# A change to a kernel

A Trainium2 kernel in raw Bass. Each change is traced through the code before it is run; then its result is given, and at the end why.

## The inputs

From the reference program:

~~~python
kernel_name = 'mk_adaln_d2_jaxref_r8_20d611'
~~~

The reference program's inputs, by name, type and shape:

~~~text
L0_attn_x: float32 [8, 256, 256]
L0_attn_Wq: float32 [256, 256]
L0_attn_Wk: float32 [256, 64]
L0_attn_Wv: float32 [256, 64]
L0_attn_Wo: float32 [256, 256]
L0_ffn_W1: float32 [1024, 256]
L0_ffn_W2: float32 [256, 1024]
L0_ffn_W3: float32 [1024, 256]
L0_c: float32 [8, 256]
L0_wmod: float32 [256, 1536]
L1_attn_Wq: float32 [256, 2048]
L1_attn_bq: float32 [2048]
L1_attn_Wk: float32 [256, 128]
L1_attn_bk: float32 [128]
L1_attn_Wv: float32 [256, 128]
L1_attn_bv: float32 [128]
L1_attn_Wo: float32 [2048, 256]
L1_attn_bo: float32 [256]
L1_ffn_gate_w: float32 [16, 256]
L1_ffn_w13: float32 [16, 352, 256]
L1_ffn_w2: float32 [16, 256, 176]
L1_ffn_sw13: float32 [704, 256]
L1_ffn_sw2: float32 [256, 352]
L1_c: float32 [8, 256]
L1_wmod: float32 [256, 1536]
~~~

## The kernel

This version passes the check below. Parts that the changes do not touch are left out, as marked.

~~~python
from contextlib import ExitStack
import concourse.bass as bass
from concourse import mybir
import numpy as np
F32 = mybir.dt.float32
F32R = mybir.dt.float32r
BF16 = mybir.dt.bfloat16
ALU = mybir.AluOpType
ACT = mybir.ActivationFunctionType
AX = mybir.AxisListType
P = 128
NB = 8
T = 256
D = 256
KC = D // P
TT = T // P
KV = 8
REP = 4
DH = 8
HID = 1024
HT = HID // P
EXP = 16
# ... lines 23 to 26 left out
MT = (MOE + P - 1) // P
HEADS1 = 16
# ... lines 29 to 32 left out
EARLY = 8
BF16_ONE = 0x3f80
NC = EXP + 1
C_ID, C_HAD, C_MASK, C_COS, C_SIN = 0, P, 2 * P, 3 * P, 3 * P + T
C_ONES = C_SIN + T
C_ALL = C_ONES + 1
S_Q = C_ALL
S_K = S_Q + REP * 2 * P
S_ALL = S_K + 2 * 2 * P
# ... lines 42 to 76 left out
def spread(ap, axis, n):
    shape = list(ap.shape)
    shape[axis] = n
    return ap.to_broadcast(shape)
def wait(eng, sem, b, per, n):
    v = b * per + n
    if isinstance(v, int) and v <= 0:
        return
    eng.wait_ge(sem, v)
# ... lines 86 to 93 stand in the diff
    def __call__(self, eng, ins, hold=True):
# ... lines 95 to 101 stand in the diff
    with ctx:
        def sb(name, shape, dt=F32):
            return ctx.enter_context(nc.sbuf_tensor(name, shape, dt))
        def sem(name):
            return ctx.enter_context(nc.semaphore(name))
        XA = sb("residual", [P, NB * TT, D])
        IDT = sb("ident", [P, P])
        ident = IDT[:, :]
        WK1 = sb("wk1", [P, KC, P])
        WV1 = sb("wv1", [P, KC, P])
        BC1 = sb("bias_kv1", [P, 2])
        WO1 = sb("wo1_summed", [P, D])
        BO1 = sb("bo1", [P, D])
        GW = sb("gate_w", [P, KC, EXP])
        CT = sb("cond_T", [P, 2, KC, NB])
        CS = sb("cond_silu", [P, 2, KC, NB])
        MODC = sb("mod_cols", [P, 2, NB, 8])
        MB_ = [sb("mod_b_attn", [P, 4]), sb("mod_b_ffn", [P, 4])]
        GB_ = [sb("gate_b_attn", [P, D]), sb("gate_b_ffn", [P, D])]
        IDB = sb("ident_bf16", [P, P], BF16)
# ... lines 122 to 143 left out
        TW = 4 * P + D
        SETUP = aliased("setup_area", [P, EARLY * 2 * TW])
        WHI_A = sb("moe_high_a", [P, EARLY, TW], F32R)
        RAW_A = aliased("moe_raw_a", [P, EARLY, TW])
        WLO_A = sb("moe_low_a", [P, EARLY, TW], F32R)
        WMOD = SETUP[:, 0:6144].rearrange("p (l k n) -> p l k n", l=2, k=KC)
        WO1RAW = SETUP[:, 0:4096].rearrange("p (h d) -> p h d", h=HEADS1)
        W2RAW = SETUP[:, 6144:8192].rearrange("p (a d) -> p a d", a=HT)
        W2PING = SETUP[:, 8192:10240].rearrange("p (a d) -> p a d", a=HT)
        SELQK = SETUP[:, 10240:10240 + S_ALL - S_Q]
# ... lines 154 to 156 left out
        CON = s0("constants", [P, C_ALL])
# ... lines 158 to 160 left out
        mask_b = s0("mask_bf16", [P, P], BF16)
        SELQ = s0("sel_q", [P, REP, 2, P], F32R)
        SELK = s0("sel_k", [P, 2, 2, P], F32R)
        WQ = s0("wq", [P, KC, 2, D])
        WK = s0("wk", [P, KC, 2, 64])
        WV = s0("wv", [P, KC, 64])
        WO = s0("wo", [P, KC, D])
        W13H = s0("w13_high", [P, KC, 2, HID], F32R)
        W13RAW = aliased("w13_raw", [P, KC, 2, HID])
        W13L = s0("w13_low", [P, KC, 2, HID], F32R)
        W2HI = s0("w2_hadamard_high", [P, HT, D], F32R)
# ... lines 172 to 178 left out
        VA = s0("v_aug", [P, TT, KV, 32])
# ... lines 180 to 182 left out
        PR = [s0("probs0", [P, 6 * T]), s0("probs1", [P, 6 * T])]
        MODR = PR[0][0:NB, :]
        GR = PR[1][0:NB, 0:2 * D].rearrange("b (s d) -> b s d", s=2)
        GT = PR[1][0:NB, 2 * D:4 * D].rearrange("b (s d) -> b s d", s=2)
        OS = s0("ctx_raw", [P, KV, T])
        W2F = OS
# ... lines 189 to 192 left out
        LATE = MT - EARLY
        LOTS = [0, 1, 3, 6, 10, 14, LATE]
# ... lines 195 to 197 left out
        SELC = sb("sel_expert", [3 * NC, MT * P], BF16)
# ... lines 199 to 217 left out
        def moe_tile(j, k, h, rows):
            hi, lo, n = (WHI_A, WLO_A, j) if j < EARLY else (WHI_B, WLO_B, j - EARLY)
            at = (2 * h + k) * P
# ... lines 221 to 224 left out
        PS = ctx.enter_context(nc.psum_tensor("psum", [P, 8, 512], F32))
        SPA = PS[:, 0:2, :].rearrange("p b n -> p (b n)")
        SPB = PS[:, 2, :]
        ring = [PS[:, i, :] for i in range(4)]
        OP = PS[:, 4, :]
# ... lines 230 to 235 stand in the diff
        B_NMT = ring[3]
        B_OT = (ring[1], ring[2], ring[3], OP)
        B_XNT, B_CTXT, B_WO = ring[0], ring[1], ring[2]
        CB = OP
        GUP1 = [PS[:, 5, :], PS[:, 6, :], PS[:, 3, :]]
        def bank1(j):
            last = MT - 1
# ... lines 243 to 258 stand in the diff
                "gate_in", "mv", "rstd", "xn", "xnT", "hT", "hT_split", "x_done")}
        L = [dict(attn=names(0, "a"), ffn=names(0, "f")), dict(attn=names(1, "a"), ffn=names(1, "f"))]
        s = {n: sem(n) for n in (
# ... lines 262 to 266 left out
            "gu1_ps", "cb_ps", "tanh1", "act1", "gated1", "hid1", "high1", "low1", "down1_used", "ffn1_read",
# ... lines 268 to 275 stand in the diff
        def xtile(b, tt):
            if isinstance(b, int):
                return XA[:, b * TT + tt, :]
# ... lines 279 to 307 left out
        def late_at(ia, jf, j):
# ... lines 309 to 311 left out
            if isinstance(jf, int) and jf == 0:
                n = 8 + j
            return n if n is not None and n < LATE else None
# ... lines 315 to 348 stand in the diff
                src = gate_rows[layer, b:b + 1, side, :] if isinstance(b, int) else \
                    gate_rows[layer, bass.ds(b, 1), side, :]
                sp.dma_start(GB_[side][:, :], spread(src, 0, P)).then_inc(n["gate_in"], 16)
            def turn0(ia, jf, nxt):
                if jf is not None:
# ... lines 354 to 359 stand in the diff
                            row = 3 * DH + hl
# ... lines 361 to 366 stand in the diff
                if prev is not None:
# ... lines 368 to 370 left out
            def store(b):
                wait(sp, L[1]["ffn"]["x_done"], b, 1, 1)
# ... lines 373 to 375 left out
            sp.wait_ge(L[0]["attn"]["x_done"], NB)
            sp.wait_ge(L[0]["ffn"]["x_done"], NB)
            for n, lot in enumerate(ld_late):
# ... lines 379 to 385 stand in the diff
        @block.gpsimd
        def _(po):
            n_ = [0]
            def step(ins):
                n_[0] += 1
# ... lines 391 to 397 stand in the diff
                st = norm_steps[layer, which]
                st.start(b)
                wait(po, m["mv"], b, 1, 1)
                wait(po, m["xn"], b, 1, 0)
                stand(po, turns["pool"])
                st(po, po.tensor_scalar(VE[side][:, :], MV[side][:, :, 1], EPS, None, ALU.add))
                po.tensor_tensor(RS[side][:, :], VE[side][:, :], HALF[:, :], ALU.pow).then_inc(m["rstd"], 1)
            def low_tile(j, b, per, high, low):
                i, _ = slot(j, per)
                wait(po, s[high], b, per, j + 1)
# ... lines 408 to 425 stand in the diff
                hi, raw, lo = (w[:, b, :] if isinstance(b, int) else
                               w[:, bass.ds(b, 1), :].rearrange("p a n -> p (a n)") for w in (WHI_A, RAW_A, WLO_A))
                if isinstance(b, int) and b == 0:
                    po.wait_ge(ld_early, 16)
                po.tensor_copy(hi, raw).then_inc(early_done, 1)
                wait(po, early_done, b, 2, 1)
                stand(po, turns["pool"])
                po.tensor_tensor(lo, raw, hi.bitcast(F32), ALU.subtract).then_inc(early_done, 1)
            def turn0(ia, jf, nxt):
# ... lines 435 to 437 left out
                if jf is not None:
                    norm(0, "ffn", jf)
                if ia is not None:
                    if isinstance(ia, int) and ia == 0:
# ... lines 442 to 448 stand in the diff
                        pb = PR[g % 2][:, 4 * T:6 * T].rearrange("p (r t) -> p r t", r=REP)
                        for n, pr in enumerate((pa, pb)):
                            wait(po, s["exp_done"], ia, 2 * KV, 2 * g + n + 1)
                            stand(po, turns["pool"])
                            po.affine_select(out=pr, in_=pr, compare_op=ALU.is_ge, fill=0.0, base=0,
                                             pattern=[[0, REP], [1, P]], channel_multiplier=-1).then_inc(s["masked"], 1)
                        if g in POOL0_CTX:
                            tile(POOL0_CTX[g])
                        if g == 4 and nxt is not None:
                            norm(0, "attn", nxt)
                    tile(7)
# ... lines 460 to 465 stand in the diff
                for j in range(MT - 1):
# ... lines 467 to 473 left out
                    if n is not None:
                        po.wait_ge(late_high, n + 1)
                        po.tensor_tensor(WLO_B[:, n, :], RAW_B[:, n, :], WHI_B[:, n, :].bitcast(F32), ALU.subtract)\
                            .then_inc(late_done, 1)
                if jf is not None:
                    low_tile(MT - 1, jf, MT, "high1", "low1")
# ... lines 480 to 490 stand in the diff
                nc.scalar.activation(HFH[:, :, :], HTT[1][:, :, :], ACT.Copy).then_inc(m["hT_split"], 1)
            def tanh0(b, j):
                wait(act, s["gu0_ps"], b, HT, j + 1)
                i, before = slot(j, HT)
                wait(act, s["low0"], b, HT, before + 1)
                nc.scalar.activation(HB[i][:, :], GUP[j % 2][:, 0:T], ACT.Tanh, scale=0.5).then_inc(s["tanh0"], 1)
            def high_tile(j, b, per, hid, used, high):
                wait(act, s[hid], b, per, j + 1)
                i, before = slot(j, per)
                wait(act, s[used], b, per, before + 1)
                nc.scalar.activation(HH[i][:, :], HB[i][:, :], ACT.Copy).then_inc(s[high], 1)
            def modulate(layer, which, b, bank):
                side = 0 if which == "attn" else 1
                m = L[layer][which]
                wait(act, mod_cols_in[layer][side], b, 1, 1)
                wait(act, m["xnT"], b, 1, 1)
                if which == "ffn":
                    wait(act, m["hT_split"], b, 2, 0)
                for k in range(KC):
                    ins = nc.scalar.activation(HTT[side][:, k, :], bank[:, k * T:(k + 1) * T], ACT.Identity,
                                               scale=MB_[side][:, 2 + k:3 + k], bias=MB_[side][:, k:k + 1])
                ins.then_inc(m["hT"], 1)
# ... lines 513 to 521 left out
            def turn0(ia, jf, nxt):
# ... lines 523 to 529 left out
                def evac_qst(m):
                    wait(act, s["qst_ps"], b, 4, m + 1)
                    half = slice(0, 2) if m % 2 == 0 else slice(2, 4)
                    nc.scalar.activation(QST[:, m // 2, half, :].rearrange("p r t -> p (r t)"), B_QST[m],
                                         ACT.Copy).then_inc(s["qst_act"], 1)
                def evac_nmT(c):
                    wait(act, s["nmT_ps"], b, 2, c + 1)
                    wait(act, rows_in[c], b, 32, 0)
                    nc.scalar.activation(NMT[:, c, :], B_NMT[0:32, 0:T], ACT.Copy).then_inc(s["nmT_done"], 1)
# ... lines 539 to 548 left out
                    split_hT(0, jf)
# ... lines 550 to 555 stand in the diff
                    high(0)
# ... lines 557 to 565 left out
                    if isinstance(b, int) and b == 0:
                        act.wait_ge(gates_stored, 32)
                        act.wait_ge(consts_ready, 1)
# ... lines 569 to 577 left out
                    if nxt is not None:
                        modulate(0, "attn", nxt, B_XNT)
                    tanh(7)
# ... lines 581 to 586 stand in the diff
                else:
                    tanh(0)
                    for j in range(1, HT):
# ... lines 590 to 596 stand in the diff
            def tanh1(b, j):
# ... lines 598 to 602 left out
            def chain(what, b):
# ... lines 604 to 607 left out
                if what == "kv":
                    wait(act, s["kv1_ps"], b, 1, 1)
                    nc.scalar.activation(KT1, ring[1][:, 0:T], ACT.Identity, bias=BC1[:, 0:1]).then_inc(s["kv1_done"], 1)
                    nc.scalar.activation(VT1, ring[1][:, T:2 * T], ACT.Identity, bias=BC1[:, 1:2]).then_inc(s["kv1_done"], 1)
                if what == "v":
                    wait(act, s["v1T_ps"], b, 1, 1)
                    nc.scalar.activation(V1.rearrange("p i d -> p (i d)"), ring[2][:, 0:T], ACT.Copy).then_inc(s["v1_done"], 1)
# ... lines 615 to 619 left out
                if what == "probsT":
                    wait(act, s["pT1_ps"], b, 1, 1)
                    nc.scalar.activation(PT1[:, :, :].rearrange("p i t -> p (i t)"), ring[2], ACT.Copy).then_inc(s["pT1_done"], 1)
                if what == "ctx":
                    wait(act, s["o1_ps"], b, 1, 1)
                    nc.scalar.activation(OT1, ring[1][:, 0:T], ACT.Copy).then_inc(s["o1_done"], 1)
# ... lines 626 to 630 left out
            def turn1(ia, jf, prev):
                if jf is not None:
# ... lines 633 to 635 left out
                    nc.scalar.activation(CTT[:, :], ring[0].bitcast(BF16)[0:3 * NC, 0:T], ACT.Copy).then_inc(s["cT_done"], 1)
                    tanh1(jf, 0)
                for j in range(MT - 1):
# ... lines 639 to 641 left out
                    if ia is not None:
# ... lines 643 to 649 stand in the diff
                        wait(act, s["gu1_ps"], jf, MT, MT)
# ... lines 651 to 655 left out
        def _(dve):
            n_ = [0]
            def step(ins):
# ... lines 659 to 677 stand in the diff
                st = norm_steps[layer, which]
                st.start(b)
                if not (layer == 0 and which == "attn" and isinstance(b, int) and b == 0):
                    shifts(layer, which, b)
                if which == "ffn":
                    wait(dve, L[layer]["attn"]["x_done"], b, 1, 1)
                elif layer == 1:
                    wait(dve, L[0]["ffn"]["x_done"], b, 1, 1)
                stand(dve, turns["dve"])
                for tt in range(TT):
                    ins = dve.bn_stats(ST[side][:, tt, :], xtile(b, tt))
                st(dve, ins)
                stand(dve, turns["dve"])
                dve.bn_aggr(MV[side][:, 0, :], ST[side][:, 0, :])
                dve.bn_aggr(MV[side][:, 1, :], ST[side][:, 1, :]).then_inc(m["mv"], 1)
            def norm(layer, which, b):
                side = 0 if which == "attn" else 1
                m = L[layer][which]
                wait(dve, m["mv"], b, 1, 1)
                wait(dve, m["rstd"], b, 1, 1)
                wait(dve, m["xnT"], b, 1, 0)
                for tt in range(TT):
                    ins = dve.tensor_scalar(XN[side][:, tt, :], xtile(b, tt), MV[side][:, tt, 0:1],
                                            RS[side][:, tt:tt + 1], ALU.subtract, ALU.mult)
                ins.then_inc(m["xn"], 1)
# ... lines 703 to 713 left out
            def residual(layer, which, b, ps, Y, st, filled, per, read, bias=None):
                m = L[layer][which]
                g = spread(GB_[0 if which == "attn" else 1][:, :].rearrange("p (a d) -> p a d", a=1), 1, TT)
                wait(dve, s[filled], b, per, per)
                wait(dve, m["gate_in"], b, 16, 16)
                src = ps.rearrange("p (t d) -> p t d", t=TT)
                if bias is not None:
                    dve.tensor_tensor(Y, src, spread(bias[:, :].rearrange("p (a d) -> p a d", a=1), 1, TT),
                                      ALU.add).then_inc(s[read], 1)
                    wait(dve, s[read], b, 1, 1)
                    st(dve, dve.tensor_tensor(Y, Y, g, ALU.mult))
                else:
# ... lines 726 to 743 stand in the diff
                    ins = dve.tensor_scalar(mc[:, a, 1, :, :], mt[:, a, 1, :, :], 1.0, None, ALU.add)
                ins.then_inc(modc_ready, 1)
# ... lines 746 to 751 stand in the diff
                if l == 1:
                    dve.wait_ge(gates_stored, 16)
# ... lines 754 to 759 stand in the diff
                o = dst.rearrange("p (n s h) d -> p n s (h d)", s=2, h=h)
                dve.tensor_tensor(o[:, :, 0, :], v[:, :, 0, :], v[:, :, 1, :], ALU.add)
                ins = dve.tensor_tensor(o[:, :, 1, :], v[:, :, 0, :], v[:, :, 1, :], ALU.subtract)
                if h < 4:
# ... lines 764 to 769 stand in the diff
                rows, n = (P if c < 2 else 64), {2: 1, 0: 2, 1: 3}[c]
# ... lines 771 to 779 left out
                dve.tensor_tensor(QR[0:rows, c, :], RT[0:rows, 0, :], RT[0:rows, 1, :], ALU.add).then_inc(s["qk_rot"], 1)
# ... lines 781 to 795 left out
            def turn0(ia, jf, nxt):
# ... lines 797 to 818 left out
                if ia is not None:
# ... lines 820 to 826 left out
                        low_hT(0, jf)
# ... lines 828 to 833 stand in the diff
                                residual0(prev)
                        if g == KV - 1:
                            split_maxima(1)
# ... lines 837 to 843 stand in the diff
                        wait(dve, s["oT_ps"], b, 4, n + 1)
                        v = B_OT[n].rearrange("p (g r e) -> p g r e", g=4, r=REP)
# ... lines 846 to 853 left out
                    for g in range(KV):
# ... lines 855 to 859 left out
                        if g in DVE0_CTX:
# ... lines 861 to 867 stand in the diff
                    contexts(2)
                    contexts(3)
                    tile(7)
                    if nxt is not None:
                        if prev is not None:
                            wait(dve, L[0]["ffn"]["x_done"], prev, 1, 1)
# ... lines 874 to 884 left out
            a1 = Steps(ch["dve_a1"], 3)
            r1 = Steps(ch["dve_r1"], 14)
# ... lines 887 to 980 left out
        def _(pe):
            mm = nc.tensor.matmul
            def xnT(layer, which, b, bank):
                side = 0 if which == "attn" else 1
                m = L[layer][which]
                wait(pe, m["xn"], b, 1, 1)
                for k in range(KC):
                    for tt in range(TT):
                        ins = nc.tensor.transpose(bank[:, k * T + tt * P:k * T + (tt + 1) * P],
                                                  XN[side][:, tt, k * P:(k + 1) * P], ident)
                ins.then_inc(m["xnT"], 1)
            def product3(out, terms, low_ready=None):
                first = True
                for mi, wi in ((0, 0), (0, 1), (1, 0)):
                    if mi == 1 and low_ready is not None:
                        low_ready()
                    for n, (w, m) in enumerate(terms):
                        last = mi == 1 and n == len(terms) - 1
# ... lines 999 to 1034 stand in the diff
                    wait(pe, L[0]["ffn"]["hT_split"], b, 2, 1)
                    low = lambda: wait(pe, L[0]["ffn"]["hT_split"], b, 2, 2)
                else:
                    low = None
                wait(pe, s["hid0"], b, HT, j - 1)
# ... lines 1040 to 1043 left out
                ins.then_inc(s["gu0_ps"], 1)
            def down(b, j, low, used, read, per, W):
# ... lines 1046 to 1051 stand in the diff
                                 start=(j == 0 and tt == 0 and n == 0), stop=(j == per - 1 and n == 2),
                                 skip_group_check=True)
# ... lines 1054 to 1060 left out
            def proj_k(b):
                wait(pe, L[0]["attn"]["hT"], b, 1, 1)
                for h in range(2):
                    for k in range(KC):
                        ins = mm(B_K[0:64, h * T:(h + 1) * T], WK[:, k, h, :], HTT[0][:, k, :],
# ... lines 1066 to 1071 stand in the diff
                                 start=(k == 0), stop=(k == KC - 1))
                ins.then_inc(s["v_ps"], 1)
            def turn0(ia, jf, nxt):
# ... lines 1075 to 1077 left out
                def parts(n):
                    if jf is not None:
# ... lines 1080 to 1091 stand in the diff
                                     start=(hl == 0), stop=(hl == 1))
# ... lines 1093 to 1106 left out
                    if jf is not None:
                        wait(pe, s["hid0"], jf, HT, 0)
# ... lines 1109 to 1144 left out
                    def maxT(c):
# ... lines 1146 to 1151 left out
                        for tt in range(TT):
                            ins = nc.tensor.transpose(B_NMT[0:32, tt * P:(tt + 1) * P],
                                                      NMS[:, tt, c, :, :, :].rearrange("p h g r -> p (h g r)").bitcast(F32), ident)
                        ins.then_inc(s["nmT_ps"], 1)
# ... lines 1156 to 1161 stand in the diff
                            q_stack(3)
# ... lines 1163 to 1212 left out
                    if nxt is not None:
                        if jf is not None:
                            wait(pe, s["hid0"], jf, HT, HT - 1)
                        proj_k(nxt)
                    wait(pe, s["ctx_done"], b, 4, 4)
                    for k in range(KC):
                        for tt in range(TT):
                            ins = nc.tensor.transpose(B_CTXT[:, k * T + tt * P:k * T + (tt + 1) * P],
                                                      CX[:, tt, k * P:(k + 1) * P], ident)
# ... lines 1222 to 1227 stand in the diff
                            ins = mm(B_WO[:, tt * D:(tt + 1) * D], CXT[:, k, tt * P:(tt + 1) * P], WO[:, k, :],
                                     start=(k == 0), stop=(k == KC - 1))
                    ins.then_inc(s["wo_ps"], 1)
                else:
                    down0(prev, HT - 2)
                    down0(prev, HT - 1)
                    wait(pe, s["hid0"], jf, HT, 0)
# ... lines 1235 to 1314 left out
            def turn1(ia, jf, prev):
# ... lines 1316 to 1331 left out
                for j in range(MT - 1):
                    if jf is not None:
# ... lines 1334 to 1336 left out
                            down1(jf, j - 1)
# ... lines 1338 to 1346 stand in the diff
def kernel(**inputs):
# ... lines 1348 to 1395 left out
~~~

## The check

Each version is built for the chip and then run in the instruction-level simulator with its race detector on. The run must end, and the outputs must be finite and agree with the reference within bounds. A version can fail by a data race, a semaphore race, a deadlock, NaN or inf, wrong values, a read of memory that it has not written, or a refusal by the build. The simulator fills memory that was never written with NaN and refuses most reads of bytes that still belong to an earlier tile.

## Change 1, to the kernel above

~~~diff
--- before.py
+++ after.py
@@ -86,8 +86,8 @@
 def stand(eng, turns):
     eng.sem_inc(turns, 1)
 class Steps:
-    def __init__(self, sem, per):
-        self.sem, self.per, self.b, self.n = sem, per, 0, 0
+    def __init__(self, sem, per, base=0):
+        self.sem, self.per, self.base, self.b, self.n = sem, per, base, 0, 0
     def start(self, b):
         assert self.n in (0, self.per), (self.sem.name if hasattr(self.sem, "name") else "", self.n, self.per)
         self.b, self.n = b, 0
@@ -95,7 +95,7 @@
         ins.then_inc(self.sem, 1)
         self.n += 1
         if hold:
-            eng.wait_ge(self.sem, self.b * self.per + self.n)
+            eng.wait_ge(self.sem, self.base + self.b * self.per + self.n)
 def adaln_two_layers(nc, x, consts, selrows, cT, wmod, wq, wk, wv, wo, w13, w2, wk1, wv1, bcol1, wo1, bo1,
                      gate, moe, gate_rows, out):
     ctx = ExitStack()
@@ -230,6 +230,8 @@
         GUP = [PS[:, 5, :], PS[:, 6, :]]
         FO = PS[:, 7, :]
         CTX = [OP, ring[3]]
+        B_MOD = [(ring[0], ring[1], ring[2]), (GUP[0], GUP[1], FO)]
+        B_MODT = [ring[3], GUP[0]]
         B_Q, B_K, B_V = (ring[0], OP), GUP[0], ring[3]
         B_KST, B_QST = ring[1], (ring[3], ring[0], ring[3], ring[3])
         B_MAX = (ring[1], ring[0], ring[2], OP)
@@ -243,16 +245,17 @@
             if j == last:
                 return GUP1[1], j - 2
             return GUP1[j % 3], (j - 3 if j >= 3 else {0: last - 3, 1: last, 2: last - 1}[j] - MT)
-        (ld_x, ld_consts, ld_w0, ld_w13, ld_w2, ld_mod, ld_wo1, ld_l1, ld_early, ld_sel) = (
+        ld_mod1, ld_selqk = sem("ld_mod1"), sem("ld_sel_qk")
+        (ld_x, ld_consts, ld_w0, ld_w13, ld_w2, ld_mod, ld_wo1, ld_rest, ld_early) = (
             sem(n) for n in ("ld_x", "ld_constants", "ld_attn0", "ld_w13", "ld_w2raw", "ld_mod", "ld_wo1raw",
-                             "ld_attn1", "ld_moe_early", "ld_sel"))
+                             "ld_rest", "ld_moe_early"))
         ld_late = [sem(f"ld_moe_late{i}") for i in range(len(LOTS) - 1)]
         gates_stored, out_stored = sem("gates_stored"), sem("out_stored")
         dve_setup, pool_setup, act_setup = sem("dve_setup"), sem("pool_setup"), sem("act_setup")
         (cs_ready, mod_ps, mod_sb, modT_ps, modc_ready, gr_ready, w2_ps, w2_ping, w2_done, w2_split, w13_split,
-         wo1_done, consts_ready, late_high, late_done, early_done) = (sem(n) for n in (
+         wo1_done, wo1_ps, consts_ready, late_high, late_done, early_done) = (sem(n) for n in (
             "cond_ready", "mod_in_psum", "mod_in_sbuf", "modT_in_psum", "mod_cols_ready", "gate_rows_ready",
-            "w2_in_psum", "w2_evacuated", "w2_ready", "w2_split", "w13_split", "wo1_ready", "consts_ready",
+            "w2_in_psum", "w2_evacuated", "w2_ready", "w2_split", "w13_split", "wo1_ready", "wo1_in_psum", "consts_ready",
             "late_high", "late_done", "early_done"))
         def names(layer, which):
             return {n: sem(f"{n}_{layer}{which}") for n in (
@@ -268,8 +271,7 @@
             "kv1_ps", "kv1_done", "v1T_ps", "v1_done", "s1_ps", "nmb1", "exp1", "p1_norm", "pT1_ps", "pT1_done",
             "o1_ps", "o1_done", "wo1_ps", "wo1_read",
             "lg_ps", "lmax", "lexp", "csplit", "cT_ps", "cT_done")}
-        ch = {k: sem("steps_" + k) for k in ("dve_a0", "dve_f0", "dve_a1", "dve_r1", "dve_n0a", "dve_n0f",
-                                             "dve_n1a", "dve_n1f", "pool_0a", "pool_0f", "pool_1a", "pool_1f")}
+        ch = {k: sem("steps_" + k) for k in ("dve_a0", "dve_f0", "dve_a1", "dve_r1", "dve_na", "dve_nf", "pool_a", "pool_f")}
         rows_in = [sem(f"rows_in{c}") for c in range(2)]
         mod_cols_in = [[sem(f"mod_cols_in_{l}{w}") for w in "af"] for l in range(2)]
         turns = {e: sem("turns_" + e) for e in ("dve", "pe", "pool")}
@@ -315,34 +317,30 @@
         block = ctx.enter_context(nc.Block())
         @block.sync
         def _(sp):
-            sp.dma_start(CT[:, :, :, :], cT).then_inc(ld_mod, 16)
+            sp.dma_start(CT[:, :, :, :], cT).then_inc(ld_x, 16)
+            sp.dma_start(XA[:, 0:TT, :], x[0:T, :].rearrange("(n p) d -> p n d", p=P)).then_inc(ld_x, 16)
+            sp.dma_start(WMOD[:, 0, :, :], wmod[:, 0, :, :]).then_inc(ld_mod, 16)
             sp.dma_start(CON[:, :], consts[:, 0:C_ALL]).then_inc(ld_consts, 16)
             sp.dma_start(IDT[:, :], consts[:, C_ID:C_ID + P]).then_inc(ld_consts, 16)
-            sp.dma_start(SELQK, consts[:, S_Q:S_ALL]).then_inc(ld_consts, 16)
-            sp.dma_start(XA[:, 0:TT, :], x[0:T, :].rearrange("(n p) d -> p n d", p=P)).then_inc(ld_x, 16)
-            sp.dma_start(WMOD, wmod).then_inc(ld_mod, 16)
-            sp.dma_start(WQ[:, :, :, :], wq).then_inc(ld_w0, 16)
+            sp.dma_start(W2RAW, w2).then_inc(ld_w2, 16)
             sp.dma_start(WK[:, :, :, :], wk).then_inc(ld_w0, 16)
             sp.dma_start(WV[:, :, :], wv).then_inc(ld_w0, 16)
-            sp.dma_start(W2RAW, w2).then_inc(ld_w2, 16)
-            sp.dma_start(WO[:, :, :], wo).then_inc(ld_w0, 16)
+            sp.dma_start(WQ[:, :, :, :], wq).then_inc(ld_w0, 16)
+            sp.dma_start(SELQK, consts[:, S_Q:S_ALL]).then_inc(ld_selqk, 16)
+            sp.dma_start(WMOD[:, 1, :, :], wmod[:, 1, :, :]).then_inc(ld_mod1, 16)
             sp.dma_start(W13RAW[:, :, :, :], w13).then_inc(ld_w13, 16)
-            sp.dma_start(XA[:, TT:NB * TT, :], x[T:NB * T, :].rearrange("(n p) d -> p n d", p=P)).then_inc(ld_x, 16)
-            sp.dma_start(WK1[:, :, :], wk1).then_inc(ld_l1, 16)
-            sp.dma_start(WV1[:, :, :], wv1).then_inc(ld_l1, 16)
-            sp.dma_start(BC1[:, :], bcol1).then_inc(ld_l1, 16)
-            sp.dma_start(BO1[:, :], spread(bo1.rearrange("(a d) -> a d", a=1), 0, P)).then_inc(ld_l1, 16)
-            sp.dma_start(GW[:, :, :], gate).then_inc(ld_l1, 16)
-            for l in range(2):
+            sp.dma_start(WO[:, :, :], wo).then_inc(ld_rest, 16)
+            sp.dma_start(XA[:, TT:NB * TT, :], x[T:NB * T, :].rearrange("(n p) d -> p n d", p=P)).then_inc(ld_rest, 16)
+            sp.dma_start(WK1[:, :, :], wk1).then_inc(ld_rest, 16)
+            sp.dma_start(WV1[:, :, :], wv1).then_inc(ld_rest, 16)
+            sp.dma_start(BC1[:, :], bcol1).then_inc(ld_rest, 16)
+            sp.dma_start(BO1[:, :], spread(bo1.rearrange("(a d) -> a d", a=1), 0, P)).then_inc(ld_rest, 16)
+            sp.dma_start(GW[:, :, :], gate).then_inc(ld_rest, 16)
+            def store_gates(l):
                 sp.wait_ge(gr_ready, l + 1)
                 sp.dma_start(gate_rows[l], GR[:, :, :]).then_inc(gates_stored, 16)
                 sp.wait_ge(gates_stored, 16 * (l + 1))
-            sp.wait_ge(mod_ps, 6)
-            sp.dma_start(WO1RAW, wo1).then_inc(ld_wo1, 16)
-            sp.wait_ge(wo1_done, 1)
-            sp.wait_ge(w2_done, 1)
-            sp.wait_ge(consts_ready, 1)
-            sp.dma_start(RAW_A[:, :, :], moe[:, 0:EARLY, :]).then_inc(ld_early, 16)
+            store_gates(0)
             def gate_row(layer, side, b):
                 n = L[layer]["attn" if side == 0 else "ffn"]
                 wait(sp, n["x_done"], b, 1, 0)
@@ -354,6 +352,13 @@
                     gate_row(0, 1, jf)
                 if ia is not None:
                     gate_row(0, 0, ia)
+                    if isinstance(ia, int) and ia == 0:
+                        store_gates(1)
+                    if isinstance(ia, int) and ia == 1:
+                        sp.wait_ge(wo1_done, 1)
+                        sp.wait_ge(w2_done, 1)
+                        sp.wait_ge(act_setup, 2)
+                        sp.dma_start(RAW_A[:, :, :], moe[:, 0:EARLY, :]).then_inc(ld_early, 16)
                     for c in range(2):
                         wait(sp, s["nmT_done"], ia, 2, c + 1)
                         for hl in range(2):
@@ -361,6 +366,9 @@
                             sp.dma_start(
                                 QST[row:P:32, c, :, :].rearrange("g r t -> g (r t)").bitcast(F32),
                                 NMT[16 * hl:16 * hl + 16, c, :]).then_inc(rows_in[c], 16)
+                    if isinstance(ia, int) and ia == 0:
+                        sp.wait_ge(mod_ps, 6)
+                        sp.dma_start(WO1RAW, wo1).then_inc(ld_wo1, 16)
             def turn1(ia, jf, prev):
                 if ia is not None:
                     gate_row(1, 0, ia)
@@ -379,7 +387,7 @@
                 lo, hi = LOTS[n], LOTS[n + 1]
                 sp.dma_start(RAW_B[:, lo:hi, :], moe[:, EARLY + lo:EARLY + hi, :]).then_inc(lot, 16)
                 if n == 1:
-                    sp.dma_start(SELC[:, :], selrows.bitcast(BF16)).then_inc(ld_sel, 16)
+                    sp.dma_start(SELC[:, :], selrows.bitcast(BF16)).then_inc(lot, 16)
             layer1_turns(sp, turn1)
             store(NB - 1)
             sp.wait_ge(out_stored, 16 * NB)
@@ -391,7 +399,7 @@
                 ins.then_inc(pool_setup, 1)
                 po.wait_ge(pool_setup, n_[0])
             step(po.memset(HALF[:, :], -0.5))
-            norm_steps = {(l, w): Steps(ch[f"pool_{l}{w[0]}"], 1) for l in (0, 1) for w in ("attn", "ffn")}
+            norm_steps = {(l, w): Steps(ch[f"pool_{w[0]}"], 1, l * NB) for l in (0, 1) for w in ("attn", "ffn")}
             def norm(layer, which, b):
                 side = 0 if which == "attn" else 1
                 m = L[layer][which]
@@ -408,18 +416,10 @@
                 po.tensor_tensor(HL[i][:, :], HB[i][:, :], HH[i][:, :].bitcast(F32), ALU.subtract)\
                     .then_inc(s[low], 1)
             def setup_splits():
-                po.wait_ge(ld_wo1, 16)
-                h = HEADS1 // 2
-                while h > 1:
-                    step(po.tensor_tensor(WO1RAW[:, 0:h, :], WO1RAW[:, 0:h, :], WO1RAW[:, h:2 * h, :], ALU.add))
-                    h //= 2
-                po.tensor_tensor(WO1[:, :], WO1RAW[:, 0, :], WO1RAW[:, 1, :], ALU.add).then_inc(wo1_done, 1)
-                po.wait_ge(w2_done, 1)
-                step(po.tensor_copy(W2HI[:, :, :], W2F[:, :, :]))
+                po.wait_ge(w2_split, 1)
                 po.tensor_tensor(W2LO[:, :, :], W2F[:, :, :], W2HI[:, :, :].bitcast(F32), ALU.subtract)\
                     .then_inc(w2_split, 1)
-                po.wait_ge(ld_w13, 16)
-                step(po.tensor_copy(W13H[:, :, :, :], W13RAW[:, :, :, :]))
+                po.wait_ge(w13_split, 1)
                 po.tensor_tensor(W13L[:, :, :, :], W13RAW[:, :, :, :], W13H[:, :, :, :].bitcast(F32), ALU.subtract)\
                     .then_inc(w13_split, 1)
             def early(b):
@@ -442,7 +442,8 @@
                         setup_splits()
                     for j in range(3):
                         tile(j)
-                    early(ia)
+                    if not (isinstance(ia, int) and ia == 0):
+                        early(ia - 1)
                     tile(3)
                     for g in range(KV):
                         pa = PR[g % 2][:, 0:4 * T].rearrange("p (r t) -> p r t", r=REP)[:, :, 0:P]
@@ -460,6 +461,7 @@
                 else:
                     for j in range(HT):
                         tile(j)
+                    early(jf)
             norm(0, "attn", 0)
             layer0_turns(po, turn0)
             def turn1(ia, jf, prev):
@@ -480,11 +482,19 @@
             layer1_turns(po, turn1)
         @block.scalar
         def _(act):
-            act.wait_ge(ld_mod, 32)
+            act.wait_ge(ld_x, 32)
             nc.scalar.activation(CS[:, :, :, :], CT[:, :, :, :], ACT.Tanh, scale=0.5).then_inc(act_setup, 1)
             act.wait_ge(w2_ps, 1)
             nc.scalar.activation(W2PING.rearrange("p a d -> p (a d)"), PS[:, 4:8, :].rearrange("p b n -> p (b n)"),
                                  ACT.Copy, scale=1.0 / 64).then_inc(w2_ping, 1)
+            def high_weights():
+                act.wait_ge(ld_selqk, 16)
+                nc.scalar.activation(SELQ[:, :, :, :], SELQK[:, 0:S_K - S_Q].rearrange("p (r h n) -> p r h n", r=REP, h=2),
+                                     ACT.Copy)
+                nc.scalar.activation(SELK[:, :, :, :], SELQK[:, S_K - S_Q:S_ALL - S_Q].rearrange("p (c h n) -> p c h n", c=2, h=2),
+                                     ACT.Copy).then_inc(act_setup, 1)
+                act.wait_ge(w2_done, 1)
+                nc.scalar.activation(W2HI[:, :, :], W2F[:, :, :], ACT.Copy).then_inc(w2_split, 1)
             def split_hT(layer, b):
                 m = L[layer]["ffn"]
                 wait(act, m["hT"], b, 1, 1)
@@ -550,6 +560,9 @@
                 if ia is not None:
                     evac_qst(0)
                     evac_qst(1)
+                    if isinstance(b, int) and b == 0:
+                        act.wait_ge(ld_w13, 16)
+                        nc.scalar.activation(W13H[:, :, :, :], W13RAW[:, :, :, :], ACT.Copy).then_inc(w13_split, 1)
                     tanh(0)
                     evac_qst(2)
                     tanh(1)
@@ -581,6 +594,9 @@
                     wait(act, s["ctxT_ps"], b, 1, 1)
                     nc.scalar.activation(CXT.rearrange("p k t -> p (k t)"), B_CTXT, ACT.Copy)\
                         .then_inc(s["ctxT_done"], 1)
+                    if isinstance(b, int) and b == 0:
+                        act.wait_ge(wo1_ps, 1)
+                        nc.scalar.activation(WO1[:, :], FO[:, 0:D], ACT.Copy).then_inc(wo1_done, 1)
                     high(7)
                     if nxt is not None:
                         start0(nxt)
@@ -590,7 +606,8 @@
                         tanh(j)
                         high(j - 1)
                     high(HT - 1)
-            modulate(0, "attn", 0, ring[3])
+            modulate(0, "attn", 0, B_XNT)
+            high_weights()
             act.wait_ge(consts_ready, 1)
             start0(0)
             layer0_turns(act, turn0)
@@ -643,7 +660,8 @@
                         chain(STEPS_ACT.get(j), ia)
                     n = late_at(ia, jf, j)
                     if n is not None:
-                        act.wait_ge(ld_late[max(i for i in range(len(ld_late)) if LOTS[i] <= n)], 16)
+                        lot = max(i for i in range(len(ld_late)) if LOTS[i] <= n)
+                        act.wait_ge(ld_late[lot], 32 if lot == 1 else 16)
                         nc.scalar.activation(WHI_B[:, n, :], RAW_B[:, n, :], ACT.Copy).then_inc(late_high, 1)
                 if ia is not None:
                     if jf is not None:
@@ -659,19 +677,12 @@
                 n_[0] += 1
                 ins.then_inc(dve_setup, 1)
                 dve.wait_ge(dve_setup, n_[0])
-            dve.wait_ge(ld_consts, 48)
-            dve.tensor_copy(SELQ[:, :, :, :], SELQK[:, 0:S_K - S_Q].rearrange("p (r h n) -> p r h n", r=REP, h=2))
-            dve.tensor_copy(SELK[:, :, :, :], SELQK[:, S_K - S_Q:S_ALL - S_Q].rearrange("p (c h n) -> p c h n", c=2, h=2))
-            dve.tensor_copy(mask_b[:, :], CON[:, C_MASK:C_MASK + P])
-            dve.tensor_copy(IDB[:, :], ident)
-            step(dve.memset(VA[:, :, :, :], 0.0))
-            dve.memset(VA[:, :, :, DH:DH + 1], 1.0).then_inc(consts_ready, 1)
             dve.wait_ge(act_setup, 1)
             step(dve.scalar_tensor_tensor(CS[:, :, :, :].rearrange("p l k b -> p (l k b)"),
                                           CS[:, :, :, :].rearrange("p l k b -> p (l k b)"), 1.0,
                                           CT[:, :, :, :].rearrange("p l k b -> p (l k b)"), ALU.add, ALU.mult))
             dve.tensor_scalar(CS[:, :, :, :], CS[:, :, :, :], 0.5, None, ALU.mult).then_inc(cs_ready, 1)
-            norm_steps = {(l, w): Steps(ch[f"dve_n{l}{w[0]}"], 1) for l in (0, 1) for w in ("attn", "ffn")}
+            norm_steps = {(l, w): Steps(ch[f"dve_n{w[0]}"], 1, l * NB) for l in (0, 1) for w in ("attn", "ffn")}
             def mean(layer, which, b):
                 side = 0 if which == "attn" else 1
                 m = L[layer][which]
@@ -726,18 +737,15 @@
                     dve.tensor_tensor(Y, src, g, ALU.mult).then_inc(s[read], 1)
                     wait(dve, s[read], b, 1, 1)
                 dve.tensor_tensor(xboth(b), xboth(b), Y, ALU.add).then_inc(m["x_done"], 1)
-            dve.wait_ge(ld_x, 16)
-            mean(0, "attn", 0)
-            norm(0, "attn", 0)
-            for l in range(2):
-                for c in range(3):
-                    dve.wait_ge(mod_ps, 3 * l + c + 1)
-                    if l == 1 and c == 0:
-                        dve.wait_ge(modT_ps, 1)
-                    dve.tensor_copy(MODR[:, c * 512:(c + 1) * 512], ring[c][0:NB, :]).then_inc(mod_sb, 1)
+            def mod_rows(l, c):
+                dve.wait_ge(mod_ps, 3 * l + c + 1)
+                if l == 1 and c == 0:
+                    dve.wait_ge(modT_ps, 1)
+                dve.tensor_copy(MODR[:, c * 512:(c + 1) * 512], B_MOD[l][c][0:NB, :]).then_inc(mod_sb, 1)
+            def mod_cols(l):
                 dve.wait_ge(mod_sb, 3 * l + 3)
                 dve.wait_ge(modT_ps, l + 1)
-                mt = ring[3][:, 0:64].rearrange("p (a s k b) -> p a s k b", a=2, s=2, k=KC)
+                mt = B_MODT[l][:, 0:64].rearrange("p (a s k b) -> p a s k b", a=2, s=2, k=KC)
                 mc = MODC[:, l, :, :].rearrange("p b (a s k) -> p a s k b", a=2, s=2)
                 for a in range(2):
                     dve.tensor_copy(mc[:, a, 0, :, :], mt[:, a, 0, :, :])
@@ -746,6 +754,7 @@
                 if l == 0:
                     dve.wait_ge(modc_ready, 1)
                     shifts(0, "attn", 0)
+            def gates(l):
                 g = MODR[:, :].rearrange("p (a c d) -> p a c d", a=2, c=3)[:, :, 2, :]
                 step(dve.scalar_tensor_tensor(GT[:, :, :], g, -1.0, g, ALU.mult, ALU.max))
                 step(dve.tensor_scalar(GT[:, :, :], GT[:, :, :], 0.25, None, ALU.max))
@@ -754,6 +763,17 @@
                 step(dve.tensor_scalar(GR[:, :, :], g, 0.0, 2.0, ALU.is_ge, ALU.mult))
                 step(dve.tensor_scalar(GR[:, :, :], GR[:, :, :], -1.0, None, ALU.add))
                 dve.tensor_tensor(GR[:, :, :], GR[:, :, :], GT[:, :, :], ALU.mult).then_inc(gr_ready, 1)
+            dve.wait_ge(ld_x, 32)
+            mean(0, "attn", 0)
+            norm(0, "attn", 0)
+            for c in range(3):
+                mod_rows(0, c)
+            mod_cols(0)
+            dve.wait_ge(ld_consts, 32)
+            dve.tensor_copy(mask_b[:, :], CON[:, C_MASK:C_MASK + P])
+            dve.tensor_copy(IDB[:, :], ident)
+            step(dve.memset(VA[:, :, :, :], 0.0))
+            dve.memset(VA[:, :, :, DH:DH + 1], 1.0).then_inc(consts_ready, 1)
             dve.wait_ge(w2_ping, 1)
             for h, src, dst in ((1, W2PING, W2RAW), (2, W2RAW, W2PING), (4, W2PING, W2F[:, :, :])):
                 v = src.rearrange("p (n s h) d -> p n s (h d)", s=2, h=h)
@@ -764,6 +784,7 @@
                     step(ins)
                 else:
                     ins.then_inc(w2_done, 1)
+            gates(0)
             a0 = Steps(ch["dve_a0"], 2 + 4)
             f0 = Steps(ch["dve_f0"], HT)
             def rotate(b, c):
@@ -828,6 +849,12 @@
                     low_qk(b, 1)
                     for g in range(KV):
                         maxima(g)
+                        if isinstance(b, int) and b == 0:
+                            if g < 3:
+                                mod_rows(1, g)
+                            if g == 3:
+                                mod_cols(1)
+                                gates(1)
                         if g == 3:
                             split_maxima(0)
                             if prev is not None:
@@ -837,7 +864,7 @@
                         if g in DVE0:
                             tile(DVE0[g])
                     if isinstance(b, int) and b == 0:
-                        dve.wait_ge(w2_split, 1)
+                        dve.wait_ge(w2_split, 2)
                     tile(4)
                     def contexts(n):
                         tt, q = n % 2, n // 2
@@ -861,7 +888,7 @@
                             tile(DVE0_CTX[g])
                         if g == 2 and nxt is not None:
                             if isinstance(nxt, int) and nxt == 1:
-                                dve.wait_ge(ld_x, 32)
+                                dve.wait_ge(ld_rest, 112)
                             mean(0, "attn", nxt)
                         if g == 5 and nxt is not None:
                             norm(0, "attn", nxt)
@@ -999,36 +1026,32 @@
                         ins = mm(out, w[wi], m[mi], start=first, stop=last)
                         first = False
                 return ins
-            pe.wait_ge(ld_consts, 48)
-            pe.wait_ge(cs_ready, 1)
-            pe.wait_ge(ld_mod, 32)
-            for l in range(2):
-                if l == 1:
-                    pe.wait_ge(mod_sb, 3)
-                for c in range(3):
-                    for k in range(KC):
-                        ins = mm(ring[c][0:NB, :], CS[:, l, k, :], WMOD[:, l, k, c * 512:(c + 1) * 512],
-                                 start=(k == 0), stop=(k == KC - 1))
-                    ins.then_inc(mod_ps, 1)
-                if l == 1:
-                    pe.wait_ge(modc_ready, 1)
+            def mod_rows(l, c):
+                for k in range(KC):
+                    ins = mm(B_MOD[l][c][0:NB, :], CS[:, l, k, :], WMOD[:, l, k, c * 512:(c + 1) * 512],
+                             start=(k == 0), stop=(k == KC - 1))
+                ins.then_inc(mod_ps, 1)
+            def mod_cols(l):
                 pe.wait_ge(mod_sb, 3 * l + 3)
                 for a in range(2):
                     for sc in range(2):
                         for k in range(KC):
                             col = (3 * a + sc) * D + k * P
                             at = ((a * 2 + sc) * KC + k) * NB
-                            ins = nc.tensor.transpose(ring[3][:, at:at + NB], MODR[:, col:col + P], ident[0:NB, 0:NB])
+                            ins = nc.tensor.transpose(B_MODT[l][:, at:at + NB], MODR[:, col:col + P], ident[0:NB, 0:NB])
                 ins.then_inc(modT_ps, 1)
+            pe.wait_ge(cs_ready, 1)
+            pe.wait_ge(ld_mod, 16)
+            for c in range(3):
+                mod_rows(0, c)
+            pe.wait_ge(ld_consts, 32)
+            mod_cols(0)
+            xnT(0, "attn", 0, B_XNT)
             pe.wait_ge(ld_w2, 16)
             for a in range(HT):
                 ins = mm(PS[:, 4 + a // 2, (a % 2) * D:(a % 2 + 1) * D], had, W2RAW[:, a, :], start=True, stop=True)
             ins.then_inc(w2_ps, 1)
-            pe.wait_ge(modc_ready, 2)
-            xnT(0, "attn", 0, ring[3])
-            pe.wait_ge(w2_ping, 1)
-            pe.wait_ge(consts_ready, 1)
-            pe.wait_ge(ld_w0, 64)
+            pe.wait_ge(ld_w0, 48)
             pe.wait_ge(w2_ping, 1)
             def gu0(b, j):
                 if j == 0:
@@ -1046,6 +1069,8 @@
                 wait(pe, s[low], b, per, j + 1)
                 if j == 0:
                     wait(pe, s[read], b, 1, 0)
+                    if per == HT and isinstance(b, int) and b == 0:
+                        pe.wait_ge(wo1_done, 1)
                 for tt in range(TT):
                     for n, (hid, w) in enumerate(((HH, W[0]), (HH, W[1]), (HL, W[0]))):
                         ins = mm(FO[:, tt * D:(tt + 1) * D], hid[slot(j, per)[0]][:, tt * P:(tt + 1) * P], w,
@@ -1066,6 +1091,8 @@
                                  start=(k == 0), stop=(k == KC - 1))
                 ins.then_inc(s["k_ps"], 1)
             def proj_v(b):
+                if isinstance(b, int) and b == 0:
+                    pe.wait_ge(modc_ready, 1)
                 for tt in range(TT):
                     for k in range(KC):
                         ins = mm(B_V[:, tt * 64:(tt + 1) * 64], HTT[0][:, k, tt * P:(tt + 1) * P], WV[:, k, :],
@@ -1080,12 +1107,15 @@
                         for what, j in PE0.get(n, ()):
                             (gu0 if what == "gu" else down0)(jf, j)
                 if isinstance(jf, int) and jf == 0:
-                    pe.wait_ge(w13_split, 1)
-                    pe.wait_ge(w2_split, 1)
+                    pe.wait_ge(w13_split, 2)
+                    pe.wait_ge(w2_split, 2)
                 if ia is not None:
                     proj_q(b, 0)
                     proj_q(b, 1)
                     wait(pe, s["qk_split"], b, 3, 1)
+                    if isinstance(b, int) and b == 0:
+                        pe.wait_ge(act_setup, 2)
+                        pe.wait_ge(consts_ready, 1)
                     for c in range(2):
                         for hl, src in enumerate((QH, QL)):
                             ins = mm(B_KST[:, c * T:(c + 1) * T], SELK[0:64, c, hl, :], src[0:64, 2, :],
@@ -1156,6 +1186,13 @@
                     for g in range(KV):
                         scores(g)
                         parts(g)
+                        if isinstance(b, int) and b == 0:
+                            if g == 0:
+                                pe.wait_ge(ld_mod1, 16)
+                            if g < 3:
+                                mod_rows(1, g)
+                            if g == 3:
+                                mod_cols(1)
                         if g == 1:
                             q_stack(2)
                         if g == 2:
@@ -1222,6 +1259,12 @@
                     ins.then_inc(s["ctxT_ps"], 1)
                     if nxt is not None:
                         proj_v(nxt)
+                    if isinstance(b, int) and b == 0:
+                        pe.wait_ge(ld_wo1, 16)
+                        for h in range(HEADS1):
+                            ins = mm(FO[:, 0:D], ident, WO1RAW[:, h, :], start=(h == 0), stop=(h == HEADS1 - 1))
+                        ins.then_inc(wo1_ps, 1)
+                        pe.wait_ge(ld_rest, 112)
                     wait(pe, s["ctxT_done"], b, 1, 1)
                     for tt in range(TT):
                         for k in range(KC):
@@ -1338,9 +1381,9 @@
                         cb(jf, j + 1)
                     if ia is not None:
                         chain(STEPS_PE.get(j), ia)
-            pe.wait_ge(ld_l1, 80)
+            pe.wait_ge(ld_rest, 112)
             pe.wait_ge(wo1_done, 1)
-            pe.wait_ge(ld_sel, 16)
+            pe.wait_ge(ld_late[1], 32)
             layer1_turns(pe, turn1)
             down1(NB - 1, MT - 2)
             down1(NB - 1, MT - 1)
~~~

### Trace

1. Hunks in order.
- `Steps` gains `base`, added to its hold wait.
- `B_MOD` (banks 0, 1, 2 for layer 0; 5, 6, 7 for layer 1) and `B_MODT` (bank 3, bank 5) are named.
- Semaphores: `ld_mod1`, `ld_selqk`, `ld_rest`, `wo1_ps` are new; `ld_l1` and `ld_sel` go; norm step chains merge over layers.
- SP: loads are reordered. `store_gates(1)`, the `WO1RAW` load and the `RAW_A` load move into turns 0 and 1; `SELC` counts on `ld_late[1]`.
- Pool: the WO1 tree and the high copies go; `early` runs one turn later.
- ACT: `high_weights`, the `W13H` copy, the `WO1` evacuation, modulate from `B_XNT`, lot 1 waits 32.
- DVE: setup is split into `mod_rows`, `mod_cols`, `gates`; layer 1 runs inside the g loop of turn 0; `w2_split` 2; `ld_rest` 112.
- PE: the same split, `wo1` as 16 identity matmuls into `FO`, new waits.

2. Load counts. `ld_x` gets CT and XA, 32; ACT and DVE wait 32. `ld_mod` gets one, 16. `ld_consts` gets CON and IDT, 32. `ld_w0` gets WK, WV, WQ, 48. `ld_rest` gets WO, XA, WK1, WV1, BC1, BO1, GW, which is 7 × 16 = 112. Every printed wait is for the full total, so the Trainium skill's DMA page, which says only the full count means landed data, is satisfied. `ld_late[1]` gets two DMAs; ACT waits `32 if lot == 1` and PE waits 32. Closed.

3. Chains. `dve_na` takes 8 increments in layer 0. Layer 1 at b=0 waits 8+0+1 = 9, at b=7 waits 16. The attn and ffn chains stay separate, and each owner issues all layer 0 steps of its kind before layer 1's. For a register b, the sum is an int plus an expression; whether that operand order is accepted rests on the library, and nothing printed argues against it.

4. Startup order. PE: `cs_ready`, `ld_mod` 16, rows into banks 0, 1, 2, then `ld_consts`, `mod_cols(0)` after `mod_sb` 3 into bank 3, then `xnT` into bank 0. Could `xnT` overwrite rows that DVE still reads? `mod_sb` 3 was waited, so bank 0 is free. DVE completes `norm(0,"attn",0)` before its mod rows; this needs `ld_x`, `act_setup` 1 from ACT's tanh and Pool's `rstd`. ACT waits `w2_ps` before modulate, and PE reaches it without needing modulate. No cycle.
`B_V` is bank 3 and DVE reads the mod columns there. `proj_v` at b=0 waits `modc_ready` 1, which is on the last DVE reader. Closed. `proj_k` writes bank 5 after the kept `pe.wait_ge(w2_ping, 1)`.

5. Constants. `SELQ` and `SELK` now come from ACT, with one increment on the second activation; `act_setup` reaches 2 after the tanh's 1. ScalarE is strict FIFO in the Trainium skill's TensorE page. PE waits `act_setup` 2 and `consts_ready` 1 just before the `B_KST` matmuls, the first printed SELK use. DVE waits `ld_consts` 32 before mask, IDB and the cosine reads.

6. `w2_split`: ACT waits `w2_done`, writes `W2HI`, value 1. Pool waits 1, writes `W2LO`, value 2. DVE waits 2 before OS, aliased by `W2F`, is reused; PE waits 2 at jf=0. `w13_split` has the same form; Pool's in-place `W13L` over the raw bytes follows ACT's read. Pool is held in `setup_splits` until ACT passes `evac_qst(1)`. That needs PE stacks, which need DVE and ACT work; Pool's `norm(0, "attn", 0)` is already issued. No cycle.

7. Layer 1 rows in turn 0. PE: `scores(0)`, `ld_mod1`, bank 5 rows (`mod_ps` 4); g=1 bank 6 (5); g=2 bank 7 (6); g=3 transposes into bank 5 after `mod_sb` 6. DVE: `maxima(0)`, then waits 4, and so on; at g=3 it waits `modT_ps` 2. Does a PE step lie behind a DVE step that waits for it? PE needs maxima at most for earlier scores, and DVE issues `maxima(g)` before `mod_rows(1, g)`, so the pair advances.
Bank 5 earlier held `B_K`. PE waits `qk_split` 1 before stacking K, after K's rotation read it. MODR was read by layer 0's transposes, and `modT_ps` 1 is waited; `gates(0)` read it through `step`s on DVE.

8. Could exps overwrite MODR, GR or GT, all in PR? ACT waits `gates_stored` 32 at b=0. This needs SP's `store_gates(1)`, placed before the `nmT_done` waits, and `gr_ready` 2 from DVE at g=3. Neither depends on an exp. `gates(1)` waits `gates_stored` 16 before the second GR. Closed, with no deadlock.
`proj_k(1)` writes bank 5 with jf None and no hid0 wait. Context matmuls before it depend on exps, which follow `gates_stored` 32, which follows `gr_ready` 2 and DVE's read of bank 5. Ordered transitively.

9. SETUP bytes. The view arithmetic and total (12288 columns) fit WHI_A as the lower 6144 and RAW_A as the upper 6144; the aliasing helper is left out.
`WMOD` occupies 0:6144 and `WO1RAW` 0:4096. SP loads WO1RAW after `mod_ps` 6, so all WMOD reads are complete. `RAW_A` covers W2RAW, W2PING and SELQK; SP waits `w2_done`, `act_setup` 2 and `wo1_done`. `early(0)` overwrites the lower half after `ld_early`, which follows all these. Closed.
Is `early` complete? ia=1..7 gives 0..6, and the last turn gives 7. The increments still total 16. The ia==1 and ia-1==0 tests need turn 1 unrolled; `layer0_turns` is left out, but the kept tests `jf == 0` in PE's turn0 for the split waits need the same turn as Python ints.

10. WO1. PE at the end of turn 0 waits `ld_wo1`, which SP issues after the row DMAs and `mod_ps` 6; those rows finish earlier in PE's own turn. Sixteen accumulating matmuls use start at h=0 and stop at h=15, all on `FO[:, 0:256]`, within one bank. Bank 7 was last read by DVE before `mod_sb` 6. ACT waits `wo1_ps` after writing CXT, and PE waits `ctxT_done` after issuing the sum, so neither blocks. `down0(0,0)` in turn 1 waits `wo1_done` before bank 7 is overwritten. Values: identity times each head slab summed equals the old tree, up to rounding.
PE then waits `ld_rest` 112 before reading WO. XA tiles 2 and on are read by DVE at nxt=1 after 112.

11. SP in turn 1 waits `wo1_done`, set by ACT near the end of turn 0 before anything of turn 1's rows. Pool's `early(0)` waits on it only afterwards. No cycle.

12. No fault was found. The riskiest new access is the layer 1 mod data in bank 5 and PR inside turn 0; `act.wait_ge(gates_stored, 32)` and `pe` waiting `mod_sb` 6 close it. Residual risk lies in the left-out turn driver and scratch aliases. The forecast is a pass.

Verdict before the run: it passes the check (chance of passing: 80 in 100).

### Result

The version passed the check.

## Why change 1 passed

A near version failed with a semaphore race:

~~~text
SemaphoreRace: SP (I-65) increments semaphore 102:ld_x from 32 to 48 and is not ordered after Activation (I-899)'s wait for it >= 32, which can be met by SP (I-52) (incremented it to 16), SP (I-53) (incremented it to 32) and also by SP (I-53) (incremented it to 32) and this update: on hardware the wait may pass after either.
~~~

From that version to this one (the hunks that bear on the fault; one other is left out):

~~~diff
--- before.py
+++ after.py
@@ -330,11 +330,11 @@
             sp.dma_start(WMOD[:, 1, :, :], wmod[:, 1, :, :]).then_inc(ld_mod1, 16)
             sp.dma_start(W13RAW[:, :, :, :], w13).then_inc(ld_w13, 16)
-            sp.dma_start(WO[:, :, :], wo).then_inc(ld_l1, 16)
-            sp.dma_start(XA[:, TT:NB * TT, :], x[T:NB * T, :].rearrange("(n p) d -> p n d", p=P)).then_inc(ld_x, 16)
-            sp.dma_start(WK1[:, :, :], wk1).then_inc(ld_l1, 16)
-            sp.dma_start(WV1[:, :, :], wv1).then_inc(ld_l1, 16)
-            sp.dma_start(BC1[:, :], bcol1).then_inc(ld_l1, 16)
-            sp.dma_start(BO1[:, :], spread(bo1.rearrange("(a d) -> a d", a=1), 0, P)).then_inc(ld_l1, 16)
-            sp.dma_start(GW[:, :, :], gate).then_inc(ld_l1, 16)
+            sp.dma_start(WO[:, :, :], wo).then_inc(ld_rest, 16)
+            sp.dma_start(XA[:, TT:NB * TT, :], x[T:NB * T, :].rearrange("(n p) d -> p n d", p=P)).then_inc(ld_rest, 16)
+            sp.dma_start(WK1[:, :, :], wk1).then_inc(ld_rest, 16)
+            sp.dma_start(WV1[:, :, :], wv1).then_inc(ld_rest, 16)
+            sp.dma_start(BC1[:, :], bcol1).then_inc(ld_rest, 16)
+            sp.dma_start(BO1[:, :], spread(bo1.rearrange("(a d) -> a d", a=1), 0, P)).then_inc(ld_rest, 16)
+            sp.dma_start(GW[:, :, :], gate).then_inc(ld_rest, 16)
             def store_gates(l):
                 sp.wait_ge(gr_ready, l + 1)
@@ -889,5 +889,5 @@
                         if g == 2 and nxt is not None:
                             if isinstance(nxt, int) and nxt == 1:
-                                dve.wait_ge(ld_x, 48)
+                                dve.wait_ge(ld_rest, 112)
                             mean(0, "attn", nxt)
                         if g == 5 and nxt is not None:
@@ -1265,5 +1265,5 @@
                             ins = mm(FO[:, 0:D], ident, WO1RAW[:, h, :], start=(h == 0), stop=(h == HEADS1 - 1))
                         ins.then_inc(wo1_ps, 1)
-                        pe.wait_ge(ld_l1, 96)
+                        pe.wait_ge(ld_rest, 112)
                     wait(pe, s["ctxT_done"], b, 1, 1)
                     for tt in range(TT):
@@ -1382,5 +1382,5 @@
                     if ia is not None:
                         chain(STEPS_PE.get(j), ia)
-            pe.wait_ge(ld_l1, 96)
+            pe.wait_ge(ld_rest, 112)
             pe.wait_ge(wo1_done, 1)
             pe.wait_ge(ld_late[1], 32)
~~~

The easiest place to break is the load count at the head of the SP queue. ACT waits `act.wait_ge(ld_x, 32)` before it reads `CT`, and DVE waits for the same 32 before it reads the first `XA` tiles.

In this version only two DMAs raise `ld_x`, so 32 is the whole total. Later `XA` tiles count on `ld_rest`, whose seven loads make 112, the only value waited for.

The near version let that third load raise `ld_x` from 32 to 48. The message says the wait for 32 "can be met by" the first two loads and also by the second load together with that update. It names Activation's wait; DVE's has the same shape but is likely, not named.

The rule comes from the message, and the Trainium skill's DMA page gives the mechanism: engines finish independently, each posting its own +1, so a later DMA's early increments can fill an earlier threshold. `CT` or `XA` could then be read stale on a chip (not run).

The kernel before the change has a similar shape, `dve.wait_ge(ld_x, 16)` with a second load raising to 32. What let it pass is not traced here, and its pass settles nothing about the chip.

The trace in hindsight. Step 2 decided it: it counted `ld_x`, `ld_mod`, `ld_consts`, `ld_w0`, `ld_rest` and `ld_late[1]` and found each printed wait on them at the full total, including `ld_x` 32 and `ld_rest` 7 × 16 = 112. That is the property the near version lacked. Step 12 named a different riskiest access, the layer 1 rows in bank 5 and PR, which no near run tests.



The result settles, for the simulator, step 3's doubt on `base` added to an expression. It also supports steps that leaned on left-out lines: the in-place `W13L` in step 6, the PE and DVE pairing around `scores` and `maxima` in step 7, the aliasing of `SETUP` and the unrolled turn 1 in step 9.

To carry over. When loads are reordered and regrouped on semaphores, check each wait that is what first shows its engine that the counted loads have landed: no later unordered DMA may raise the semaphore past its threshold; each such wait should count every DMA on that semaphore whose increment is ordered neither after the wait nor after the increments that the wait counts.
